# A change to a kernel

A Trainium2 kernel in raw Bass. Each change is traced through the code before it is run; then its result is given, and at the end why.

## The kernel

This version passes the check below.

~~~python
from contextlib import ExitStack
import concourse.bass as bass
from concourse import mybir
F32 = mybir.dt.float32
BF16 = mybir.dt.bfloat16
I32 = mybir.dt.int32
U32 = mybir.dt.uint32
ALU = mybir.AluOpType
ACT = mybir.ActivationFunctionType
P = 128
F = 26
K = 32
Q4 = P // K
NB = 2048
BLK = 2 * P
BLOCKS = NB // BLK
TILES = NB // P
OCT = 4
H = 128
D1, D2, DC = 512, 256, 16
C, X, Y = 0, 10, 18
GROUPS = ((C, X), (X, Y), (Y, F))
ARRIVAL = ((X, Y), (Y, F), (C, X))
def place(segs, c):
    out = []
    for s in segs:
        out.append((c,) + s)
        c += (s[1] - s[0]) * (s[3] - s[2])
    return out, c
SEG_XY, C_ONE = place([(X, Y, Y, F)], F)
SEG_IN, NQ = place([(l, l + 1, l, hi) for lo, hi in GROUPS for l in range(lo, hi)], C_ONE + 1)
LO0, HI0 = X, C_ONE
LO1, HI1 = C_ONE, NQ
R0, R1 = HI0 - LO0, HI1 - LO1
NF = F - X
N0 = 1 + X
N1 = 1 + F
GJ = P // NF
S_0, S_1 = 0, N0
S_AB = N0 + N1
NS = S_AB + 2
V1_C = 0
V1_X = V1_C + X * F
V1_Y = V1_X + (Y - X) * (F - X)
V1_U = V1_Y + (F - Y) ** 2
V1W = V1_U + 1
DPARTS = "hhmmlh"
WPARTS = "hmhmhl"
assert R0 <= P and R1 <= P and N0 * Q4 * 8 <= 512 and N1 * Q4 * 4 <= 512 and V1W <= 512
def weight_scale(np):
    w = np.zeros((P, NS), np.float32)
    w[NF:R0, S_0:S_0 + N0] = 1.0
    w[0, S_1 + 1:S_1 + N1] = 1.0
    for c, l, _, _, hi in SEG_IN:
        lo = next(a for a, b in GROUPS if b == hi)
        for m in range(l, hi):
            r = c - LO1 + m - l
            w[r, S_1] = 0.5 if l == m else 1.0
            for j in range(F):
                if not lo <= j < m:
                    w[r, S_1 + 1 + j] = 1.0 / {1: 6, 2: 2, 3: 1}[len({l, m, j})]
    w[:GJ * NF, S_AB] = 1.0
    w[:(X - GJ) * NF, S_AB + 1] = 1.0
    return w
def dlrm_program(nc, ids, tables, dense_t, w1, w2t, b1, b2, wt1, bt1, wt2, bt2, wt3, scale, ident, out):
    with ExitStack() as ctx:
        def sb(name, shape, dt=F32):
            return ctx.enter_context(nc.sbuf_tensor(name + "_sb", shape, dt))
        def sem(name):
            return ctx.enter_context(nc.semaphore(name))
        bank = ctx.enter_context(nc.psum_tensor("bank", [P, 8, 512], F32))
        T_BANK = (0, 1)
        HALF_BANK = (2, 3)
        TOP_BANK = (4, 5)
        Z_BANK = (7, 6)
        T = sb("sums", [P, NS, BLK])
        T0, T1, GA = T[:, S_0:S_0 + N0], T[:, S_1:S_1 + N1], T[:, S_AB:NS]
        SP = T[:, :, P:P + P]
        Q_W = NQ * K
        shared = sb("shared", [P, max(F * V1W, Q_W + NS * H)])
        V1 = shared[:, 0:F * V1W].rearrange("p (j x) -> p j x", x=V1W)
        V = shared[:, Q_W:Q_W + NS * H].rearrange("p (s h) -> p s h", h=H)
        Q = [sb("products0", [P, NQ, K])[:], shared[:, 0:Q_W].rearrange("p (c b) -> p c b", b=K)]
        BD = [sb(f"blockdiag{u}", [P, K, Q4, N1]) for u in range(2)]
        E = [sb(f"embedding{u}", [P, F * K]) for u in range(2)]
        idx_all = sb("idx_all", [P, NB // P, F], I32)
        idx = [sb(f"idx{u}", [P, F], I32) for u in range(2)]
        w1_sb = sb("w1", [P, F, F])
        w1s = sb("w1_sym", [P, V1W])
        w2_sb = sb("w2", [P, F, H])
        scale_sb = sb("scale", [P, NS])
        ident_sb = sb("ident", [P, P])
        b_sb = sb("cin_bias", [P, 2])
        bk_sb = sb("cin_bias_k", [P, 2])
        dense_parts = sb("dense_parts", [len(DPARTS) * DC, NB], BF16)
        wt1d_parts = sb("w_top1_dense_parts", [len(WPARTS) * DC, D1], BF16)
        wt1_sb = sb("w_top1", [P, 2, D1])
        bt1_sb = sb("b_top1", [P, D1 // P])
        wt2_sb = sb("w_top2", [P, D1 // P, D2])
        bt2_sb = sb("b_top2", [P, D2 // P])
        wt3_sb = sb("w_top3", [P, D2 // P])
        M1, M2 = D1 // P, D2 // P
        top = sb("top_activations", [P, 2 + M1 + M2, BLK])
        z_sb, h1_sb, h2_sb = top[:, 0:2], top[:, 2:2 + M1], top[:, 2 + M1:2 + M1 + M2]
        dense_f32 = top[0:DC].rearrange("p c b -> p (c b)")[:, 0:NB]
        early = Q[0][0:DC].rearrange("p c b -> p (c b)")
        dense_mid = early[:, 0:NB // 2].bitcast(BF16)
        dense_low = early[:, NB // 2:NB].bitcast(BF16)
        wt1d_f32 = early[:, NB:NB + D1]
        wt1d_mid = early[:, NB + D1:NB + D1 + D1 // 2].bitcast(BF16)
        wt1d_low = early[:, NB + D1 + D1 // 2:NB + 2 * D1].bitcast(BF16)
        y_sb = sb("y", [1, BLK])
        s_ids = sem("ids_loaded")
        s_w1load = sem("w1_loaded")
        s_w2load = [sem(f"w2_loaded{n}") for n in range(2)]
        s_cload = sem("constants_loaded")
        s_tload = sem("top_weights_loaded")
        s_zero = sem("blockdiag_zeroed")
        s_dload = sem("dense_loaded")
        s_cast = sem("dense_part_rounded")
        s_rest = sem("dense_rest_ready")
        s_parts = sem("dense_parts_spread")
        s_w1s = sem("w1_sym_ready")
        s_v1 = sem("v1_products_ready")
        s_v1c = [sem("v1_copied_by_act"), sem("v1_copied_by_dve")]
        s_add = sem("weight_sums_step")
        s_vt = sem("weights_transposed")
        s_v = sem("weights_scaled")
        s_bk = sem("cin_bias_ready")
        s_idx = [sem(f"tile_indices_copied{u}") for u in range(2)]
        s_emb = [[sem(f"embeddings_gathered{u}_{n}") for n in range(3)] for u in range(2)]
        s_et = [sem(f"embeddings_transposed{u}") for u in range(2)]
        s_q0 = [sem(f"rows0_operands_ready{u}") for u in range(2)]
        s_q1 = [sem(f"rows1_operands_ready{u}") for u in range(2)]
        s_p0 = sem("octet_rows0_ready")
        s_p1 = [sem(f"half_rows1_ready{u}") for u in range(2)]
        s_e0 = [sem(f"rows0_copied{r}") for r in range(2)]
        s_e1 = [sem(f"rows1_copied{k}") for k in range(2)]
        s_gab = sem("gram_ab_moved")
        s_z2 = sem("z2_ready")
        s_z1 = sem("z1_ready")
        s_zc = sem("z_copied")
        s_h1 = sem("h1_ready")
        s_h1c = sem("h1_copied")
        s_h2 = sem("h2_ready")
        s_h2c = sem("h2_copied")
        s_y = sem("y_ready")
        s_yc = sem("y_copied")
        s_out = sem("y_stored")
        FREE = 1
        HALVES = 2 * OCT
        SLABS = [*range(S_1 + 1), *range(S_AB, NS), *range(S_1 + 1, S_AB)]
        QUADS = -(-NS // 4)
        W_BANKS = 6
        COLS = (slice(0, P), slice(P, BLK))
        block = ctx.enter_context(nc.Block())
        @block.sync
        def _(sp):
            sp.dma_start(w1_sb[:], w1).then_inc(s_w1load, 16)
            sp.dma_start(w1s[:, V1W - 1:V1W], b1).then_inc(s_w1load, 16)
            sp.dma_start(w2_sb[:, 0:6, :], w2t[:, 0:6, :]).then_inc(s_w2load[0], 16)
            sp.dma_start(w2_sb[:, 6:F, :], w2t[:, 6:F, :]).then_inc(s_w2load[1], 16)
            for dst, src in ((scale_sb[:], scale), (ident_sb[:], ident), (b_sb[:, 0:1], b1), (b_sb[:, 1:2], b2)):
                sp.dma_start(dst, src).then_inc(s_cload, 16)
            sp.dma_start(dense_f32, dense_t).then_inc(s_dload, 16)
            sp.dma_start(wt1d_f32, wt1[2 * H:2 * H + DC]).then_inc(s_dload, 16)
            for dst, src in ((wt1_sb[:], wt1[0:2 * H].rearrange("(c p) n -> p c n", p=P)),
                             (wt2_sb[:], wt2.rearrange("(c p) n -> p c n", p=P)),
                             (bt1_sb[:], bt1), (bt2_sb[:], bt2), (wt3_sb[:], wt3)):
                sp.dma_start(dst, src).then_inc(s_tload, 16)
            sp.wait_ge(s_cast, 6)
            for parts, dst, src in ((DPARTS, dense_parts, {"h": dense_parts[0:DC], "m": dense_mid, "l": dense_low}),
                                    (WPARTS, wt1d_parts, {"h": wt1d_parts[0:DC], "m": wt1d_mid, "l": wt1d_low})):
                for n in range(1, len(parts)):
                    sp.dma_start(dst[n * DC:(n + 1) * DC, :], src[parts[n]]).then_inc(s_parts, 16)
            y_tiles = out.rearrange("(t b) o -> t o b", b=P)
            def spread_gram(t, u):
                for r in range(2):
                    sp.wait_ge(s_e0[r], OCT // 2 * (t + 1) + FREE)
                for j in range(X):
                    r = j % GJ * NF
                    sp.dma_start(GA[r:r + NF, j // GJ, COLS[u]], T0[0:NF, 1 + j, COLS[u]]).then_inc(s_gab, 16)
            def store(t, u):
                sp.wait_ge(s_yc, t + 1)
                sp.dma_start(y_tiles[t], y_sb[:, COLS[u]]).then_inc(s_out, 16)
            spread_gram(0, 0)
            spread_gram(1, 1)
            store(0, 0)
            with sp.Fori(1, BLOCKS) as g:
                for u in range(2):
                    spread_gram(2 * g + u, u)
                    store(2 * g + u - 1, 1 - u)
            store(TILES - 1, 1)
            sp.wait_ge(s_out, 16 * (TILES + FREE))
        @block.gpsimd
        def _(pool):
            pool.wait_ge(s_ids, 16)
            with pool.Fori(0, BLOCKS) as g:
                for u in range(2):
                    pool.wait_ge(s_et[u], 3 * g + FREE)
                    pool.tensor_copy(idx[u][:], idx_all[:, 2 * g + u, :]).then_inc(s_idx[u], 1)
                    pool.wait_ge(s_idx[u], g + 1)
                    pool.nop(nofuse=True)
                    for n, (lo, hi) in enumerate(ARRIVAL):
                        for f in range(lo, hi):
                            pool.indirect_dma_start(
                                out=E[u][:, f * K:(f + 1) * K], out_offset=None, in_=tables[f],
                                in_offset=bass.IndirectOffsetOnAxis(ap=idx[u][:, f:f + 1].bitcast(U32), axis=0),
                            ).then_inc(s_emb[u][n], 16)
        @block.tensor
        def _(pe):
            pe.wait_ge(s_w1load, 32)
            pe.wait_ge(s_w1s, 1)
            for j in range(F):
                if j in (0, 6):
                    pe.wait_ge(s_w2load[j // 6], 16)
                if j >= 8:
                    pe.wait_ge(s_v1c[j % 2], (j - 8) // 2 + 1)
                pe.matmul(bank[:, j % 8, 0:V1W], w2_sb[:, j, :], w1s[:], start=True, stop=True).then_inc(s_v1, 1)
            for k in range(2):
                pe.wait_ge(s_v1c[k], F // 2)
            for u in range(2):
                pe.sem_inc(s_p1[u], FREE)
            def weight_transposes():
                pe.wait_ge(s_add, 4)
                pe.wait_ge(s_cload, 16 * 4)
                for k in range(2):
                    pe.wait_ge(s_e0[k], OCT // 2 + FREE)
                    pe.wait_ge(s_e1[k], OCT + FREE)
                for i in range(QUADS):
                    if i >= W_BANKS:
                        pe.wait_ge(s_v, 4 * (i - W_BANKS + 1))
                    for n, s in enumerate(SLABS[4 * i:4 * i + 4]):
                        mm = pe.transpose(bank[:, i % W_BANKS, n * H:(n + 1) * H], SP[:, s, :], ident_sb[:])
                    mm.then_inc(s_vt, 1)
            def rows0_sums(g, u, t):
                pe.wait_ge(s_q0[u], g + 1)
                for o in range(OCT):
                    r = o % 2
                    pe.wait_ge(s_e0[r], OCT // 2 * t + o // 2 + FREE)
                    for b in range(8):
                        mm = pe.matmul(bank[0:R0, T_BANK[r], b * Q4 * N0:(b + 1) * Q4 * N0],
                                       Q[u][:, LO0:HI0, 8 * o + b], BD[u][:, 8 * o + b, :, 0:N0],
                                       start=True, stop=True)
                    mm.then_inc(s_p0, 1)
            def rows1_sums(g, u, t, octets):
                if octets[0] == 0:
                    pe.wait_ge(s_q1[u], g + 1)
                for o in octets:
                    for k in range(2):
                        pe.wait_ge(s_e1[k], OCT * t + o + FREE)
                        for b in range(4):
                            mm = pe.matmul(bank[0:R1, HALF_BANK[k], b * Q4 * N1:(b + 1) * Q4 * N1],
                                           Q[u][:, LO1:HI1, 8 * o + 4 * k + b],
                                           BD[u][:, 8 * o + 4 * k + b, :, 0:N1], start=True, stop=True)
                        mm.then_inc(s_p1[u], 1)
            def z_sums(t, u, first=False):
                z1, z2 = (bank[:, Z_BANK[k], 0:P] for k in range(2))
                pe.wait_ge(s_zc, 2 * t + FREE)
                for r in range(2):
                    pe.wait_ge(s_e0[r], OCT // 2 * (t + 1) + FREE)
                if first:
                    pe.wait_ge(s_v, SLABS.index(S_1 + 1))
                for s in range(1, N0):
                    pe.matmul(z2, V[0:R0, S_0 + s, :], T0[0:R0, s, COLS[u]], start=(s == 1), stop=False)
                pe.matmul(z1, V[0:R0, S_0, :], T0[0:R0, 0, COLS[u]], start=True, stop=False)
                pe.wait_ge(s_gab, 16 * X * (t + 1))
                for c, rows in enumerate((GJ * NF, (X - GJ) * NF)):
                    pe.matmul(z1, V[0:rows, S_AB + c, :], GA[0:rows, c, COLS[u]], start=False, stop=False)
                for k in range(2):
                    pe.wait_ge(s_e1[k], OCT * (t + 1) + FREE)
                pe.matmul(z1, V[0:R1, S_1, :], T1[0:R1, 0, COLS[u]], start=False, stop=True).then_inc(s_z1, 1)
                for s in range(1, N1):
                    if first and s % 4 == 1:
                        pe.wait_ge(s_v, min(SLABS.index(S_1 + s) + 4, NS))
                    mm = pe.matmul(z2, V[0:R1, S_1 + s, :], T1[0:R1, s, COLS[u]], start=False, stop=(s == N1 - 1))
                mm.then_inc(s_z2, 1)
            def top1(t, u, first=False):
                if not first:
                    pe.wait_ge(s_yc, t)
                pe.wait_ge(s_zc, 2 * (t + 1) + FREE)
                for c in range(M1):
                    n = slice(c * P, (c + 1) * P)
                    h = bank[:, TOP_BANK[c % 2], 0:P]
                    if c >= 2:
                        pe.wait_ge(s_h1c, M1 * t + c - 1)
                    pe.matmul(h, wt1_sb[:, 0, n], z_sb[:, 0, COLS[u]], start=True, stop=False)
                    pe.matmul(h, wt1_sb[:, 1, n], z_sb[:, 1, COLS[u]], start=False, stop=False)
                    pe.matmul(h, wt1d_parts[:, n], dense_parts[:, bass.ds(P * t, P)],
                              start=False, stop=True).then_inc(s_h1, 1)
            def top2(t, u):
                pe.wait_ge(s_h1c, M1 * (t + 1))
                for c in range(M2):
                    for k in range(M1):
                        mm = pe.matmul(bank[:, TOP_BANK[c], 0:P], wt2_sb[:, k, c * P:(c + 1) * P],
                                       h1_sb[:, k, COLS[u]], start=(k == 0), stop=(k == M1 - 1))
                    mm.then_inc(s_h2, 1)
            def top3(t, u):
                pe.wait_ge(s_h2c, M2 * (t + 1))
                for k in range(M2):
                    mm = pe.matmul(bank[0:1, TOP_BANK[0], 0:P], wt3_sb[:, k:k + 1], h2_sb[:, k, COLS[u]],
                                   start=(k == 0), stop=(k == M2 - 1))
                mm.then_inc(s_y, 1)
            def tile(g, u, first=False):
                t = 2 * g + u
                rows0_sums(g, u, t)
                top1(t - 1, 1 - u, first)
                rows1_sums(g, u, t, (0, 1))
                top2(t - 1, 1 - u)
                rows1_sums(g, u, t, (2, 3))
                top3(t - 1, 1 - u)
                z_sums(t, u)
            rows0_sums(0, 0, 0)
            rows1_sums(0, 0, 0, range(OCT))
            weight_transposes()
            z_sums(0, 0, first=True)
            pe.wait_ge(s_tload, 16 * 5)
            pe.wait_ge(s_parts, 16 * 10)
            tile(0, 1, first=True)
            with pe.Fori(1, BLOCKS) as g:
                tile(g, 0)
                tile(g, 1)
            top1(TILES - 1, 1)
            top2(TILES - 1, 1)
            top3(TILES - 1, 1)
        @block.scalar
        def _(act):
            act.dma_start(idx_all[:], ids.rearrange("(t p) f -> p t f", p=P)).then_inc(s_ids, 16)
            def round_parts(n):
                if n == 0:
                    act.wait_ge(s_dload, 32)
                else:
                    act.wait_ge(s_rest, 2 * n)
                act.activation((dense_parts[0:DC, :], dense_mid, dense_low)[n], dense_f32, ACT.Copy).then_inc(s_cast, 1)
                act.activation((wt1d_parts[0:DC, :], wt1d_mid, wt1d_low)[n], wt1d_f32, ACT.Copy).then_inc(s_cast, 1)
            act.sem_inc(s_out, 16 * FREE)
            act.sem_inc(s_zc, FREE)
            for r in range(2):
                act.sem_inc(s_e0[r], FREE)
                act.sem_inc(s_e1[r], FREE)
            for u in range(2):
                ins = act.memzero(BD[u][:])
            ins.then_inc(s_zero, 1)
            for j in range(0, F, 2):
                act.wait_ge(s_v1, j + 1)
                act.activation(V1[:, j, :], bank[:, j % 8, 0:V1W], ACT.Copy).then_inc(s_v1c[0], 1)
                if j in (6, 12, 18):
                    round_parts(j // 6 - 1)
            T0o = T0.rearrange("p j (u q o b) -> p u o j q b", u=2, q=Q4, o=OCT)
            T1o = T1.rearrange("p j (u q o k b) -> p u o k j q b", u=2, q=Q4, o=OCT, k=2)
            def copy_rows0(t, u):
                for o in range(OCT):
                    r = o % 2
                    act.wait_ge(s_p0, OCT * t + o + 1)
                    act.activation(T0o[0:R0, u, o],
                                   bank[0:R0, T_BANK[r], 0:8 * Q4 * N0].rearrange("p (b q j) -> p j q b", b=8, q=Q4),
                                   ACT.Copy).then_inc(s_e0[r], 1)
            def copy_rows1(g, u, octets):
                for o in octets:
                    for k in range(2):
                        act.wait_ge(s_p1[u], HALVES * g + 2 * o + k + 1 + FREE)
                        act.activation(T1o[0:R1, u, o, k],
                                       bank[0:R1, HALF_BANK[k], 0:4 * Q4 * N1].rearrange(
                                           "p (b q j) -> p j q b", b=4, q=Q4),
                                       ACT.Copy).then_inc(s_e1[k], 1)
            def copy_z(t, u):
                for k, ready in ((0, s_z1), (1, s_z2)):
                    act.wait_ge(ready, t + 1)
                    act.activation(z_sb[:, k, COLS[u]], bank[:, Z_BANK[k], 0:P], ACT.Identity,
                                   bias=bk_sb[:, k:k + 1]).then_inc(s_zc, 1)
            def copy_h1(t, u):
                for c in range(M1):
                    act.wait_ge(s_h1, M1 * t + c + 1)
                    act.activation(h1_sb[:, c, COLS[u]], bank[:, TOP_BANK[c % 2], 0:P], ACT.Relu,
                                   bias=bt1_sb[:, c:c + 1]).then_inc(s_h1c, 1)
            def copy_h2(t, u):
                for c in range(M2):
                    act.wait_ge(s_h2, M2 * t + c + 1)
                    act.activation(h2_sb[:, c, COLS[u]], bank[:, TOP_BANK[c], 0:P], ACT.Relu,
                                   bias=bt2_sb[:, c:c + 1]).then_inc(s_h2c, 1)
            def copy_y(t, u):
                act.wait_ge(s_out, 16 * (t + FREE))
                act.wait_ge(s_y, t + 1)
                act.activation(y_sb[:, COLS[u]], bank[0:1, TOP_BANK[0], 0:P], ACT.Copy).then_inc(s_yc, 1)
            def tile(g, u):
                t = 2 * g + u
                copy_rows0(t, u)
                copy_h1(t - 1, 1 - u)
                copy_rows1(g, u, (0, 1))
                copy_h2(t - 1, 1 - u)
                copy_rows1(g, u, (2, 3))
                copy_y(t - 1, 1 - u)
                copy_z(t, u)
            copy_rows0(0, 0)
            copy_rows1(0, 0, range(OCT))
            act.wait_ge(s_add, 4)
            act.wait_ge(s_cload, 16 * 4)
            for i, s in enumerate(SLABS):
                if i % 4 == 0:
                    act.wait_ge(s_vt, i // 4 + 1)
                act.activation(V[:, s, :], bank[:, i // 4 % W_BANKS, i % 4 * H:(i % 4 + 1) * H], ACT.Copy,
                               scale=scale_sb[:, s:s + 1]).then_inc(s_v, 1)
            act.wait_ge(s_tload, 16 * 5)
            act.mul(bk_sb[:], b_sb[:], float(K)).then_inc(s_bk, 1)
            act.wait_ge(s_bk, 1)
            act.wait_ge(s_parts, 16 * 10)
            copy_z(0, 0)
            tile(0, 1)
            with act.Fori(1, BLOCKS) as g:
                tile(g, 0)
                tile(g, 1)
            copy_h1(TILES - 1, 1)
            copy_h2(TILES - 1, 1)
            copy_y(TILES - 1, 1)
        @block.vector
        def _(dve):
            for u in range(2):
                dve.sem_inc(s_et[u], FREE)
            def pairs(t, j0, j1, l0, l1, m0, m1):
                lo = min(l0, m0)
                at, first, rows = ((V1_C, C, X), (V1_X, X, Y - X), (V1_Y, Y, F - Y))[(lo >= X) + (lo >= Y)]
                width = F - first
                v = t[:, :, at:at + rows * width].rearrange("p j (l m) -> p j l m", m=width)
                if l1 <= first + rows and m0 >= first:
                    return v[:, j0:j1, l0 - first:l1 - first, m0 - first:m1 - first]
                assert m1 <= first + rows and l0 >= first
                return v[:, j0:j1, m0 - first:m1 - first, l0 - first:l1 - first].rearrange("p j m l -> p j l m")
            def less_part(n):
                dve.wait_ge(s_cast, 2 * n + 2)
                dve.tensor_tensor(dense_f32, dense_f32, (dense_parts[0:DC, :], dense_mid)[n],
                                  ALU.subtract).then_inc(s_rest, 1)
                dve.tensor_tensor(wt1d_f32, wt1d_f32, (wt1d_parts[0:DC, :], wt1d_mid)[n],
                                  ALU.subtract).then_inc(s_rest, 1)
            w1v = w1s[:].unsqueeze(1)
            turned = w1_sb[:].rearrange("p m l -> p l m")
            dve.wait_ge(s_w1load, 32)
            for l0, l1 in GROUPS:
                ins = dve.tensor_tensor(pairs(w1v, 0, 1, l0, l1, l0, F).squeeze(1), w1_sb[:, l0:l1, l0:F],
                                        turned[:, l0:l1, l0:F], ALU.add)
            ins.then_inc(s_w1s, 1)
            dve.memset(SP, 0.0).then_inc(s_add, 1)
            dve.wait_ge(s_zero, 1)
            for u in range(2):
                for q in range(Q4):
                    dve.memset(BD[u][q * K:(q + 1) * K, :, q, 0:1], 1.0)
            for j in range(1, F, 2):
                dve.wait_ge(s_v1, j + 1)
                dve.tensor_copy(V1[:, j, :], bank[:, j % 8, 0:V1W]).then_inc(s_v1c[1], 1)
                if j in (9, 15):
                    less_part(j // 6 - 1)
            def tile_operands(g, u):
                dve.wait_ge(s_p1[u], HALVES * g + FREE)
                for n, (lo, hi) in enumerate(ARRIVAL):
                    dve.wait_ge(s_emb[u][n], 16 * (hi - lo) * (g + 1))
                    dve.transpose(Q[u][:, lo:hi, :].rearrange("p i b -> p (i b)"),
                                  E[u][:, lo * K:hi * K]).then_inc(s_et[u], 1)
                    dve.wait_ge(s_et[u], 3 * g + n + 1 + FREE)
                    for q in range(Q4):
                        rows = slice(q * K, (q + 1) * K)
                        ins = dve.tensor_copy(BD[u][rows, :, q, 1 + lo:1 + hi],
                                              Q[u][rows, lo:hi, :].rearrange("p i b -> p b i"))
                    if n == 2:
                        ins.then_inc(s_q0[u], 1)
                    segs = [seg for seg in SEG_IN if seg[4] == hi] + (SEG_XY if n == 1 else [])
                    for c, l0, l1, m0, m1 in segs:
                        L, M = l1 - l0, m1 - m0
                        ins = dve.tensor_tensor(
                            Q[u][:, c:c + L * M, :].rearrange("p (l m) b -> p l m b", l=L),
                            Q[u][:, l0:l1, :].unsqueeze(2).broadcast_to([P, L, M, K]),
                            Q[u][:, m0:m1, :].unsqueeze(1).broadcast_to([P, L, M, K]), ALU.mult)
                ins.then_inc(s_q1[u], 1)
            dve.wait_ge(s_parts, 16 * 10)
            dve.memset(Q[0][:, C_ONE, :], 1.0)
            tile_operands(0, 0)
            for k in range(2):
                dve.wait_ge(s_v1c[k], F // 2)
            dve.wait_ge(s_add, 1)
            dve.wait_ge(s_w1s, 1)
            parts = [(S_0 + 1, LO0, C, X, seg) for seg in SEG_XY]
            for seg in SEG_IN:
                l = seg[1]
                cuts = (C, F) if l < X else (C, X, F) if l < Y else (C, X, Y, F)
                parts += [(S_1 + 1, LO1, j0, j1, seg) for j0, j1 in zip(cuts, cuts[1:])]
            def target(s0, c0, j0, j1, seg):
                c, l0, l1, m0, m1 = seg
                n = (l1 - l0) * (m1 - m0)
                return SP[:, s0 + j0:s0 + j1, c - c0:c - c0 + n].rearrange("p j (l m) -> p j l m", l=l1 - l0)
            for s0, c0, j0, j1, seg in parts:
                _, l0, l1, m0, m1 = seg
                ins = dve.tensor_tensor(target(s0, c0, j0, j1, seg), pairs(V1, j0, j1, l0, l1, m0, m1),
                                        pairs(V1, m0, m1, l0, l1, j0, j1).rearrange("p m l j -> p j l m"), ALU.add)
            ins.then_inc(s_add, 1)
            dve.wait_ge(s_add, 2)
            for s0, c0, j0, j1, seg in parts:
                _, l0, l1, m0, m1 = seg
                ins = dve.tensor_tensor(target(s0, c0, j0, j1, seg), target(s0, c0, j0, j1, seg),
                                        pairs(V1, l0, l1, m0, m1, j0, j1).rearrange("p l m j -> p j l m"), ALU.add)
            ins.then_inc(s_add, 1)
            dve.tensor_copy(SP[:, S_1 + 1:S_1 + 1 + F, C_ONE - LO1], V1[:, :, V1_U])
            for s, c0, segs in ((S_0, LO0, SEG_XY), (S_1, LO1, SEG_IN)):
                for c, l0, l1, m0, m1 in segs:
                    n = (l1 - l0) * (m1 - m0)
                    dve.tensor_copy(SP[:, s:s + 1, c - c0:c - c0 + n].rearrange("p s (l m) -> p s l m", l=l1 - l0),
                                    pairs(w1v, 0, 1, l0, l1, m0, m1))
            for c, (ja, jb) in enumerate(((0, GJ), (GJ, X))):
                ins = dve.tensor_copy(
                    SP[:, S_AB + c:S_AB + c + 1, 0:(jb - ja) * NF].rearrange("p s (j i) -> p s j i", i=NF),
                    pairs(w1v, 0, 1, ja, jb, X, F))
            ins.then_inc(s_add, 1)
            dve.wait_ge(s_add, 4)
            dve.memset(Q[1][:, C_ONE, :], 1.0)
            tile_operands(0, 1)
            with dve.Fori(1, BLOCKS) as g:
                tile_operands(g, 0)
                tile_operands(g, 1)
def kernel(**inputs):
    import numpy as np
    import concourse.bacc as bacc
    from concourse import mybir
    from concourse.bass_utils import run_bass_kernel_spmd as run
    nc = bacc.Bacc("TRN2", target_bir_lowering=False, num_devices=1)
    arrays = {}
    def given(name, a):
        arrays[name] = np.ascontiguousarray(a)
        return nc.dram_tensor(name, arrays[name].shape, mybir.dt.from_np(arrays[name].dtype),
                              kind="ExternalInput").ap()
    args = [
        given("ids", inputs["ids"]),
        [given(f"tbl_{f}", inputs[f"tbl_{f}"]) for f in range(F)],
        given("dense_t", np.asarray(inputs["dense_ctx"]).T),
        given("w1", inputs["L0_rec_W1"]),
        given("w2t", np.asarray(inputs["L0_rec_W2"]).transpose(1, 2, 0)),
        given("b1", np.asarray(inputs["L0_rec_b1"]).reshape(H, 1)),
        given("b2", np.asarray(inputs["L0_rec_b2"]).reshape(H, 1)),
        given("w_top1_in", inputs["W_top1"]),
        given("b_top1_in", np.asarray(inputs["b_top1"]).reshape(D1 // P, P).T),
        given("w_top2_in", inputs["W_top2"]),
        given("b_top2_in", np.asarray(inputs["b_top2"]).reshape(D2 // P, P).T),
        given("w_top3_in", np.asarray(inputs["W_top3"]).reshape(D2 // P, P).T),
        given("weight_scale", weight_scale(np)),
        given("identity", np.eye(P, dtype=np.float32)),
    ]
    out = nc.dram_tensor("y_out", (NB, 1), F32, kind="ExternalOutput").ap()
    dlrm_program(nc, *args, out)
    return run(nc, [arrays], core_ids=[0]).results[0]["y_out"]
~~~

## The check

Each version is built for the chip and then run in the instruction-level simulator with its race detector on. The run must end, and the outputs must be finite and agree with the reference within bounds. A version can fail by a data race, a semaphore race, a deadlock, NaN or inf, wrong values, a read of memory that it has not written, or a refusal by the build. The simulator fills memory that was never written with NaN and refuses most reads of bytes that still belong to an earlier tile.

## Change 1, to the kernel above

~~~diff
--- before.py
+++ after.py
@@ -47,6 +47,17 @@
 DPARTS = "hhmmlh"
 WPARTS = "hmhmhl"
 assert R0 <= P and R1 <= P and N0 * Q4 * 8 <= 512 and N1 * Q4 * 4 <= 512 and V1W <= 512
+LOOKUP, LR = {1: 1000, 5: 1000, 9: 1250}, 125
+CHUNK0 = {}
+LCH = 0
+for _f, _rows in LOOKUP.items():
+    CHUNK0[_f] = LCH
+    LCH += _rows // LR
+NL, PARTS = len(LOOKUP), 3
+def chunks_of(f):
+    return range(CHUNK0[f], CHUNK0[f] + LOOKUP[f] // LR)
+def row_numbers(np):
+    return np.concatenate([np.arange(rows).reshape(LR, rows // LR) for rows in LOOKUP.values()], 1).astype(np.int32)
 def weight_scale(np):
     w = np.zeros((P, NS), np.float32)
     w[NF:R0, S_0:S_0 + N0] = 1.0
@@ -62,7 +73,7 @@
     w[:GJ * NF, S_AB] = 1.0
     w[:(X - GJ) * NF, S_AB + 1] = 1.0
     return w
-def dlrm_program(nc, ids, tables, dense_t, w1, w2t, b1, b2, wt1, bt1, wt2, bt2, wt3, scale, ident, out):
+def dlrm_program(nc, ids, ids_lookup, rows, tables, dense_t, w1, w2t, b1, b2, wt1, bt1, wt2, bt2, wt3, scale, ident, out):
     with ExitStack() as ctx:
         def sb(name, shape, dt=F32):
             return ctx.enter_context(nc.sbuf_tensor(name + "_sb", shape, dt))
@@ -72,7 +83,8 @@
         T_BANK = (0, 1)
         HALF_BANK = (2, 3)
         TOP_BANK = (4, 5)
-        Z_BANK = (7, 6)
+        LOOKUP_BANK = 6
+        Z_BANK = 7
         T = sb("sums", [P, NS, BLK])
         T0, T1, GA = T[:, S_0:S_0 + N0], T[:, S_1:S_1 + N1], T[:, S_AB:NS]
         SP = T[:, :, P:P + P]
@@ -110,6 +122,12 @@
         wt1d_mid = early[:, NB + D1:NB + D1 + D1 // 2].bitcast(BF16)
         wt1d_low = early[:, NB + D1 + D1 // 2:NB + 2 * D1].bitcast(BF16)
         y_sb = sb("y", [1, BLK])
+        rows_sb = sb("row_numbers", [LR, LCH], I32)
+        table_parts = sb("table_parts", [LR, LCH, PARTS, K], BF16)
+        ids_sb = [sb(f"lookup_ids{u}", [LR, NL, P], I32) for u in range(2)]
+        one_hot = sb("one_hot", [LR, LCH, P], BF16)
+        at = NB + 2 * D1
+        table_f32 = Q[0][0:LR].rearrange("p c b -> p (c b)")[:, at:at + LCH * K].rearrange("p (c k) -> p c k", k=K)
         s_ids = sem("ids_loaded")
         s_w1load = sem("w1_loaded")
         s_w2load = [sem(f"w2_loaded{n}") for n in range(2)]
@@ -117,6 +135,10 @@
         s_tload = sem("top_weights_loaded")
         s_zero = sem("blockdiag_zeroed")
         s_dload = sem("dense_loaded")
+        s_lids = [sem(f"lookup_ids_loaded{u}") for u in range(2)]
+        s_hot = sem("one_hot_ready")
+        s_look = sem("lookup_ready")
+        s_lrow = sem("lookup_rows_copied")
         s_cast = sem("dense_part_rounded")
         s_rest = sem("dense_rest_ready")
         s_parts = sem("dense_parts_spread")
@@ -137,8 +159,7 @@
         s_e0 = [sem(f"rows0_copied{r}") for r in range(2)]
         s_e1 = [sem(f"rows1_copied{k}") for k in range(2)]
         s_gab = sem("gram_ab_moved")
-        s_z2 = sem("z2_ready")
-        s_z1 = sem("z1_ready")
+        s_z = sem("z_ready")
         s_zc = sem("z_copied")
         s_h1 = sem("h1_ready")
         s_h1c = sem("h1_copied")
@@ -153,6 +174,8 @@
         QUADS = -(-NS // 4)
         W_BANKS = 6
         COLS = (slice(0, P), slice(P, BLK))
+        def gathered(lo, hi):
+            return [f for f in range(lo, hi) if f not in LOOKUP]
         block = ctx.enter_context(nc.Block())
         @block.sync
         def _(sp):
@@ -160,15 +183,24 @@
             sp.dma_start(w1s[:, V1W - 1:V1W], b1).then_inc(s_w1load, 16)
             sp.dma_start(w2_sb[:, 0:6, :], w2t[:, 0:6, :]).then_inc(s_w2load[0], 16)
             sp.dma_start(w2_sb[:, 6:F, :], w2t[:, 6:F, :]).then_inc(s_w2load[1], 16)
+            def load_lookup_ids(t, u):
+                sp.dma_start(ids_sb[u][:], ids_lookup[:, bass.ds(P * t, P)].unsqueeze(0).broadcast_to([LR, NL, P])
+                             ).then_inc(s_lids[u], 16)
+            load_lookup_ids(0, 0)
+            sp.dma_start(rows_sb[:], rows).then_inc(s_dload, 16)
+            for f in LOOKUP:
+                sp.dma_start(table_f32[:, chunks_of(f)[0]:chunks_of(f)[-1] + 1],
+                             tables[f].rearrange("(p c) k -> p c k", p=LR)).then_inc(s_dload, 16)
+            sp.dma_start(dense_f32, dense_t).then_inc(s_dload, 16)
+            sp.dma_start(wt1d_f32, wt1[2 * H:2 * H + DC]).then_inc(s_dload, 16)
+            load_lookup_ids(1, 1)
             for dst, src in ((scale_sb[:], scale), (ident_sb[:], ident), (b_sb[:, 0:1], b1), (b_sb[:, 1:2], b2)):
                 sp.dma_start(dst, src).then_inc(s_cload, 16)
-            sp.dma_start(dense_f32, dense_t).then_inc(s_dload, 16)
-            sp.dma_start(wt1d_f32, wt1[2 * H:2 * H + DC]).then_inc(s_dload, 16)
             for dst, src in ((wt1_sb[:], wt1[0:2 * H].rearrange("(c p) n -> p c n", p=P)),
                              (wt2_sb[:], wt2.rearrange("(c p) n -> p c n", p=P)),
                              (bt1_sb[:], bt1), (bt2_sb[:], bt2), (wt3_sb[:], wt3)):
                 sp.dma_start(dst, src).then_inc(s_tload, 16)
-            sp.wait_ge(s_cast, 6)
+            sp.wait_ge(s_cast, 9)
             for parts, dst, src in ((DPARTS, dense_parts, {"h": dense_parts[0:DC], "m": dense_mid, "l": dense_low}),
                                     (WPARTS, wt1d_parts, {"h": wt1d_parts[0:DC], "m": wt1d_mid, "l": wt1d_low})):
                 for n in range(1, len(parts)):
@@ -183,13 +215,20 @@
             def store(t, u):
                 sp.wait_ge(s_yc, t + 1)
                 sp.dma_start(y_tiles[t], y_sb[:, COLS[u]]).then_inc(s_out, 16)
+            def tile(g, u, last=False):
+                t = 2 * g + u
+                spread_gram(t, u)
+                if not last:
+                    sp.wait_ge(s_hot, NL * t)
+                    load_lookup_ids(t + 1, 1 - u)
+                store(t - 1, 1 - u)
             spread_gram(0, 0)
-            spread_gram(1, 1)
-            store(0, 0)
-            with sp.Fori(1, BLOCKS) as g:
-                for u in range(2):
-                    spread_gram(2 * g + u, u)
-                    store(2 * g + u - 1, 1 - u)
+            tile(0, 1)
+            with sp.Fori(1, BLOCKS - 1) as g:
+                tile(g, 0)
+                tile(g, 1)
+            tile(BLOCKS - 1, 0)
+            tile(BLOCKS - 1, 1, last=True)
             store(TILES - 1, 1)
             sp.wait_ge(s_out, 16 * (TILES + FREE))
         @block.gpsimd
@@ -202,7 +241,7 @@
                     pool.wait_ge(s_idx[u], g + 1)
                     pool.nop(nofuse=True)
                     for n, (lo, hi) in enumerate(ARRIVAL):
-                        for f in range(lo, hi):
+                        for f in gathered(lo, hi):
                             pool.indirect_dma_start(
                                 out=E[u][:, f * K:(f + 1) * K], out_offset=None, in_=tables[f],
                                 in_offset=bass.IndirectOffsetOnAxis(ap=idx[u][:, f:f + 1].bitcast(U32), axis=0),
@@ -254,8 +293,18 @@
                                            Q[u][:, LO1:HI1, 8 * o + 4 * k + b],
                                            BD[u][:, 8 * o + 4 * k + b, :, 0:N1], start=True, stop=True)
                         mm.then_inc(s_p1[u], 1)
+            def lookup(t, first=False):
+                if not first:
+                    pe.wait_ge(s_lrow, t)
+                for i, f in enumerate(LOOKUP):
+                    pe.wait_ge(s_hot, NL * t + i + 1)
+                    for c in chunks_of(f):
+                        mm = pe.matmul(bank[:, LOOKUP_BANK, i * PARTS * K:(i + 1) * PARTS * K], one_hot[:, c, :],
+                                       table_parts[:, c].rearrange("p s k -> p (s k)"),
+                                       start=(c == chunks_of(f)[0]), stop=(c == chunks_of(f)[-1]))
+                mm.then_inc(s_look, 1)
             def z_sums(t, u, first=False):
-                z1, z2 = (bank[:, Z_BANK[k], 0:P] for k in range(2))
+                z1, z2 = (bank[:, Z_BANK, k * P:(k + 1) * P] for k in range(2))
                 pe.wait_ge(s_zc, 2 * t + FREE)
                 for r in range(2):
                     pe.wait_ge(s_e0[r], OCT // 2 * (t + 1) + FREE)
@@ -263,18 +312,18 @@
                     pe.wait_ge(s_v, SLABS.index(S_1 + 1))
                 for s in range(1, N0):
                     pe.matmul(z2, V[0:R0, S_0 + s, :], T0[0:R0, s, COLS[u]], start=(s == 1), stop=False)
-                pe.matmul(z1, V[0:R0, S_0, :], T0[0:R0, 0, COLS[u]], start=True, stop=False)
-                pe.wait_ge(s_gab, 16 * X * (t + 1))
-                for c, rows in enumerate((GJ * NF, (X - GJ) * NF)):
-                    pe.matmul(z1, V[0:rows, S_AB + c, :], GA[0:rows, c, COLS[u]], start=False, stop=False)
                 for k in range(2):
                     pe.wait_ge(s_e1[k], OCT * (t + 1) + FREE)
-                pe.matmul(z1, V[0:R1, S_1, :], T1[0:R1, 0, COLS[u]], start=False, stop=True).then_inc(s_z1, 1)
                 for s in range(1, N1):
                     if first and s % 4 == 1:
                         pe.wait_ge(s_v, min(SLABS.index(S_1 + s) + 4, NS))
-                    mm = pe.matmul(z2, V[0:R1, S_1 + s, :], T1[0:R1, s, COLS[u]], start=False, stop=(s == N1 - 1))
-                mm.then_inc(s_z2, 1)
+                    pe.matmul(z2, V[0:R1, S_1 + s, :], T1[0:R1, s, COLS[u]], start=False, stop=(s == N1 - 1))
+                pe.matmul(z1, V[0:R0, S_0, :], T0[0:R0, 0, COLS[u]], start=True, stop=False)
+                pe.matmul(z1, V[0:R1, S_1, :], T1[0:R1, 0, COLS[u]], start=False, stop=False)
+                pe.wait_ge(s_gab, 16 * X * (t + 1))
+                for c, rows in enumerate((GJ * NF, (X - GJ) * NF)):
+                    mm = pe.matmul(z1, V[0:rows, S_AB + c, :], GA[0:rows, c, COLS[u]], start=False, stop=(c == 1))
+                mm.then_inc(s_z, 1)
             def top1(t, u, first=False):
                 if not first:
                     pe.wait_ge(s_yc, t)
@@ -301,25 +350,32 @@
                     mm = pe.matmul(bank[0:1, TOP_BANK[0], 0:P], wt3_sb[:, k:k + 1], h2_sb[:, k, COLS[u]],
                                    start=(k == 0), stop=(k == M2 - 1))
                 mm.then_inc(s_y, 1)
-            def tile(g, u, first=False):
+            def tile(g, u, first=False, last=False):
                 t = 2 * g + u
                 rows0_sums(g, u, t)
                 top1(t - 1, 1 - u, first)
                 rows1_sums(g, u, t, (0, 1))
                 top2(t - 1, 1 - u)
                 rows1_sums(g, u, t, (2, 3))
+                if not last:
+                    lookup(t + 1)
                 top3(t - 1, 1 - u)
                 z_sums(t, u)
+            pe.wait_ge(s_cast, 9)
+            lookup(0, first=True)
             rows0_sums(0, 0, 0)
             rows1_sums(0, 0, 0, range(OCT))
+            lookup(1)
             weight_transposes()
             z_sums(0, 0, first=True)
             pe.wait_ge(s_tload, 16 * 5)
             pe.wait_ge(s_parts, 16 * 10)
             tile(0, 1, first=True)
-            with pe.Fori(1, BLOCKS) as g:
+            with pe.Fori(1, BLOCKS - 1) as g:
                 tile(g, 0)
                 tile(g, 1)
+            tile(BLOCKS - 1, 0)
+            tile(BLOCKS - 1, 1, last=True)
             top1(TILES - 1, 1)
             top2(TILES - 1, 1)
             top3(TILES - 1, 1)
@@ -328,11 +384,12 @@
             act.dma_start(idx_all[:], ids.rearrange("(t p) f -> p t f", p=P)).then_inc(s_ids, 16)
             def round_parts(n):
                 if n == 0:
-                    act.wait_ge(s_dload, 32)
+                    act.wait_ge(s_dload, 16 * (3 + NL))
                 else:
-                    act.wait_ge(s_rest, 2 * n)
+                    act.wait_ge(s_rest, 3 * n)
                 act.activation((dense_parts[0:DC, :], dense_mid, dense_low)[n], dense_f32, ACT.Copy).then_inc(s_cast, 1)
                 act.activation((wt1d_parts[0:DC, :], wt1d_mid, wt1d_low)[n], wt1d_f32, ACT.Copy).then_inc(s_cast, 1)
+                act.activation(table_parts[:, :, n, :], table_f32, ACT.Copy).then_inc(s_cast, 1)
             act.sem_inc(s_out, 16 * FREE)
             act.sem_inc(s_zc, FREE)
             for r in range(2):
@@ -364,9 +421,9 @@
                                            "p (b q j) -> p j q b", b=4, q=Q4),
                                        ACT.Copy).then_inc(s_e1[k], 1)
             def copy_z(t, u):
-                for k, ready in ((0, s_z1), (1, s_z2)):
-                    act.wait_ge(ready, t + 1)
-                    act.activation(z_sb[:, k, COLS[u]], bank[:, Z_BANK[k], 0:P], ACT.Identity,
+                act.wait_ge(s_z, t + 1)
+                for k in range(2):
+                    act.activation(z_sb[:, k, COLS[u]], bank[:, Z_BANK, k * P:(k + 1) * P], ACT.Identity,
                                    bias=bk_sb[:, k:k + 1]).then_inc(s_zc, 1)
             def copy_h1(t, u):
                 for c in range(M1):
@@ -426,11 +483,22 @@
                 assert m1 <= first + rows and l0 >= first
                 return v[:, j0:j1, m0 - first:m1 - first, l0 - first:l1 - first].rearrange("p j m l -> p j l m")
             def less_part(n):
-                dve.wait_ge(s_cast, 2 * n + 2)
-                dve.tensor_tensor(dense_f32, dense_f32, (dense_parts[0:DC, :], dense_mid)[n],
-                                  ALU.subtract).then_inc(s_rest, 1)
-                dve.tensor_tensor(wt1d_f32, wt1d_f32, (wt1d_parts[0:DC, :], wt1d_mid)[n],
-                                  ALU.subtract).then_inc(s_rest, 1)
+                dve.wait_ge(s_cast, 3 * n + 3)
+                for rest, part in ((dense_f32, (dense_parts[0:DC, :], dense_mid)[n]),
+                                   (wt1d_f32, (wt1d_parts[0:DC, :], wt1d_mid)[n]),
+                                   (table_f32, table_parts[:, :, n, :])):
+                    dve.tensor_tensor(rest, rest, part, ALU.subtract).then_inc(s_rest, 1)
+            def one_hot_columns(g, u, f):
+                i, n = list(LOOKUP).index(f), len(chunks_of(f))
+                chunks = slice(CHUNK0[f], CHUNK0[f] + n)
+                dve.wait_ge(s_lids[u], 16 * (g + 1))
+                dve.tensor_tensor(one_hot[:, chunks, :], ids_sb[u][:, i:i + 1, :].broadcast_to([LR, n, P]),
+                                  rows_sb[:, chunks].unsqueeze(2).broadcast_to([LR, n, P]),
+                                  ALU.is_equal).then_inc(s_hot, 1)
+            def lookup_columns(g, u):
+                dve.wait_ge(s_look, 2 * g + u)
+                for f in LOOKUP:
+                    one_hot_columns(g, u, f)
             w1v = w1s[:].unsqueeze(1)
             turned = w1_sb[:].rearrange("p m l -> p l m")
             dve.wait_ge(s_w1load, 32)
@@ -443,15 +511,26 @@
             for u in range(2):
                 for q in range(Q4):
                     dve.memset(BD[u][q * K:(q + 1) * K, :, q, 0:1], 1.0)
+            dve.wait_ge(s_dload, 16 * (3 + NL))
             for j in range(1, F, 2):
                 dve.wait_ge(s_v1, j + 1)
                 dve.tensor_copy(V1[:, j, :], bank[:, j % 8, 0:V1W]).then_inc(s_v1c[1], 1)
                 if j in (9, 15):
                     less_part(j // 6 - 1)
+                if j in (11, 17, 19):
+                    one_hot_columns(0, 0, tuple(LOOKUP)[(11, 17, 19).index(j)])
             def tile_operands(g, u):
+                dve.wait_ge(s_look, 2 * g + u + 1)
+                for i, f in enumerate(LOOKUP):
+                    ins = dve.tensor_reduce(
+                        E[u][:, f * K:(f + 1) * K],
+                        bank[:, LOOKUP_BANK, i * PARTS * K:(i + 1) * PARTS * K].rearrange("p (s k) -> p k s", k=K),
+                        mybir.AxisListType.X, ALU.add)
+                ins.then_inc(s_lrow, 1)
+                dve.wait_ge(s_lrow, 2 * g + u + 1)
                 dve.wait_ge(s_p1[u], HALVES * g + FREE)
                 for n, (lo, hi) in enumerate(ARRIVAL):
-                    dve.wait_ge(s_emb[u][n], 16 * (hi - lo) * (g + 1))
+                    dve.wait_ge(s_emb[u][n], 16 * len(gathered(lo, hi)) * (g + 1))
                     dve.transpose(Q[u][:, lo:hi, :].rearrange("p i b -> p (i b)"),
                                   E[u][:, lo * K:hi * K]).then_inc(s_et[u], 1)
                     dve.wait_ge(s_et[u], 3 * g + n + 1 + FREE)
@@ -509,10 +588,12 @@
             ins.then_inc(s_add, 1)
             dve.wait_ge(s_add, 4)
             dve.memset(Q[1][:, C_ONE, :], 1.0)
+            lookup_columns(0, 1)
             tile_operands(0, 1)
             with dve.Fori(1, BLOCKS) as g:
-                tile_operands(g, 0)
-                tile_operands(g, 1)
+                for u in range(2):
+                    lookup_columns(g, u)
+                    tile_operands(g, u)
 def kernel(**inputs):
     import numpy as np
     import concourse.bacc as bacc
@@ -526,6 +607,8 @@
                               kind="ExternalInput").ap()
     args = [
         given("ids", inputs["ids"]),
+        given("ids_lookup", np.asarray(inputs["ids"]).T[list(LOOKUP)]),
+        given("row_number", row_numbers(np)),
         [given(f"tbl_{f}", inputs[f"tbl_{f}"]) for f in range(F)],
         given("dense_t", np.asarray(inputs["dense_ctx"]).T),
         given("w1", inputs["L0_rec_W1"]),
~~~

### Trace

1. Hunks in order.
   - New constants LOOKUP, LR=125, `CHUNK0`, `LCH`, `chunks_of`, `row_numbers`; `dlrm_program` gains two arguments.
   - LOOKUP_BANK 6 is new and Z_BANK becomes the single bank 7.
   - New SBUF: `rows_sb`, `table_parts`, `ids_sb`, `one_hot`. `table_f32` is a view in Q[0].
   - New semaphores `s_lids`, `s_hot`, `s_look`, `s_lrow`; `s_z` replaces `s_z1` and `s_z2`.
   - SP: new loads, the `s_cast` wait goes to 9, the tile loop is re-peeled.
   - Pool skips tables 1, 5, 9.
   - PE: `lookup`, reordered `z_sums`, re-peeled loop.
   - ACT: a third part per rounding, a single wait in `copy_z`.
   - DVE: residuals, one-hot columns, `tensor_reduce` into E.
   - Host inputs.

2. Shapes. LCH = 8+8+10 = 26. C_ONE = 26+64 = 90 and NQ = 91+55+36+36 = 218, so Q[0] has 6976 columns. `at` = 2048+1024 = 3072 and the view ends at 3072+832 = 3904. The last `early` view ends at 3072, so nothing overlaps and the view fits.

3. Space, in bytes per partition.
   - Old: T 40960, shared 12096*4 = 48384, products0 27904, BD 27648, E 6656, idx_all 1664, idx 208, w1 2704, w1s 1812, w2 13312, scale and ident 672, biases 16, dense parts 4096, wt1d parts 1024, wt1 4096, bt1 16, wt2 4096, bt2 and wt3 16, top 8192, y 1024. The sum is 194500.
   - New: 104 + 4992 + 3072 + 6656 = 14824. The total is 209324.
   - The Trainium skill gives about 208 KiB usable, 212992 bytes. About 3668 remain; small alignment padding over some thirty tensors does not use that up.

4. Are the initial loads counted right? `s_dload` gets rows 1, tables 3, dense 1, wt1d 1: six DMAs, 96. ACT and DVE both wait `16 * (3 + NL)` = 96, the full total, so no partial count can satisfy it.

5. Could the rounding chain stall the V1 loop? ACT rounds after j=6, 12, 18; DVE subtracts after j=9, 15.
   - `less_part(0)` waits `s_cast` 3, which ACT gives after j=6. Round 1 waits `s_rest` 3.
   - `less_part(1)` waits `s_cast` 6, given after ACT j=12. Round 2 waits `s_rest` 6, from DVE j=15.
   - PE at j=15 needs only `s_v1c[1]` 4, the DVE copy of j=7; at j=20 it needs the ACT copy of j=12, which precedes round 1.
   No cycle. In-place subtraction follows ACT's read through `s_cast`, and ACT's next read follows through `s_rest`.

6. Can Q[0] be overwritten while `table_f32` is still in use? Apart from the in-place subtractions of step 5, DVE writes Q[0] only after `dve.wait_ge(s_parts, 16 * 10)`. SP issues those ten DMAs after `sp.wait_ge(s_cast, 9)`, so ACT's last read of the view is complete.

7. Lookup values. Row p*8+c (p*10+c for table 9) sits at partition p, chunk c, matching `reshape(LR, rows // LR)`. Integers at this size are exact in fp32. The matmul gives out[batch, s*32+k] with columns 0..287 in one bank. Three bf16 parts times an exact 0/1 sum back to the fp32 row; `"p (s k) -> p k s"` puts s innermost for the reduce. Host ids `.T[[1,5,9]]` give [3, 2048], and the order is that of `enumerate(LOOKUP)`. Table row counts come from unprinted inputs; the rearrange implies those stated.

8. Do the three `start` groups in bank 6 spoil one another? The skill's PSUM page says `first_mm` clears written bits over the bank, not data. Each group runs to its end before the next starts, so no partial sum is lost. The same question arises for z in bank 7: z2 now finishes all 36 matmuls (10 and 26) before z1's `start=True`, and z1's four then run on without another start. The old interleaving would have failed in one bank; the reorder removes that.

9. Bank 6 handovers. V1 uses banks 0..7, but PE waits both `s_v1c` at 13 before `lookup(0)`. `lookup(t)` overwrites after `s_lrow` t; DVE reduces after `s_look` t+1. Weight transposes use banks 0..5. For bank 7, `z_sums` waits `s_zc` 2t+1, and ACT reads both halves after `s_z` t+1, carried by the last matmul; PE completes matmuls in order.

10. The z waits. In the first pass `s_v` >= 14 covers slabs 0..11 and S_AB; the loop waits 18, 22, ... 40 for the others. T1 is read after the `s_e1` waits, GA after `s_gab`. Next spread into GA for t+2 waits on `s_e0`, which ACT raises only after its `copy_z(t)`; that waited for `s_z`. Ordered.

11. `one_hot` is a single buffer. DVE rewrites it for t after `s_look` >= t, i.e. `lookup(t-1)` complete; PE reads table i after `s_hot` 3t+i+1. First use needs no wait. Tile 1: `s_look` 1, then `s_hot` 4..6; tile 15: `s_look` 15, `s_hot` 46..48.

12. `ids_sb`. Loads 0 and 1 are in the prologue. SP tile t loads t+1 after `s_hot` 3t, so tile t-1, the last user of that slot, has been compared. At t=1 that is 3; at t=14 it is 42, loading 15; t=15 loads none. Each slot has its own semaphore, and its next increment follows DVE's previous wait. 5-way DMA completion is met by the full 16.

13. Is there a cycle among SP, PE, DVE in the steady state? PE in tile 1 reaches `lookup(2)` needing ids 2. SP sends them after `spread_gram(1, 1)`, which needs only rows0 of tile 1, already copied, and before `store(0, 0)`, which needs `top3` after the lookup. DVE operands for tile 1 finish before, since rows1 used them; then `lookup_columns(1, 0)` needs `s_look` 2, satisfied by `lookup(1)`. In the prologue, `lookup(1)` waits DVE past `s_add` 4, which the transposes right after it wait for anyway. Tile 8 repeats the pattern, and at tile 15 `last` omits both the load and the lookup. Fori ranges 1..6 plus the two peeled tiles give 16 on SP and PE, matching 1..7 on ACT and DVE.

14. E. Gathers and reduces write separate 32-column slices. The reduce overwrites after DVE's own waits on `s_et` for the earlier tile; transposes read after `s_lrow`. Counts are 8, 8, 7 gathers, matching `len(gathered(lo, hi))`.

15. Operand legality. `tensor_reduce` has one PSUM input and fp32 SBUF output; the compare has two SBUF inputs from partition 0. Contraction over 125 partitions initialises every operand row that is read. The broadcast DMA source may repeat, and its destination names each element once.

16. Weighing: no fault stands. The riskiest access is `lookup(t)` reusing `one_hot` and bank 6, closed by `dve.wait_ge(s_look, 2 * g + u)` and `pe.wait_ge(s_lrow, t)`. The remaining doubt is the narrow SBUF margin and unseen builder limits. The forecast is a pass.

Verdict before the run: it passes the check (chance of passing: 84 in 100).

### Result

The version passed the check.

## Why change 1 passed

A near version deadlocked:

~~~text
DeadlockException: Deadlock detected!
simulate(): machine quiescent with 46 timeline(s) still parked — deadlock:
  core 0 I-109: parked on SemWait { wait: SyncWait { sync_type: semaphore, id: 153, ant_name: Some("y_copied"), wait_mode: sem_ge_imm, wait_value: Some(1), wait_reg: None }, receive_overhead_ns: 0 }
  core 0 I-1832: parked on SemWait { wait: SyncWait { sync_type: semaphore, id: 152, ant_name: Some("y_ready"), wait_mode: sem_ge_imm, wait_value: Some(1), wait_reg: None }, receive_overhead_ns: 8 }
[cut]
~~~

From that version to this one:

~~~diff
--- before.py
+++ after.py
@@ -216,13 +216,18 @@
                 sp.wait_ge(s_yc, t + 1)
                 sp.dma_start(y_tiles[t], y_sb[:, COLS[u]]).then_inc(s_out, 16)
+            def tile(g, u, last=False):
+                t = 2 * g + u
+                spread_gram(t, u)
+                if not last:
+                    sp.wait_ge(s_hot, NL * t)
+                    load_lookup_ids(t + 1, 1 - u)
+                store(t - 1, 1 - u)
             spread_gram(0, 0)
-            spread_gram(1, 1)
-            store(0, 0)
-            with sp.Fori(1, BLOCKS) as g:
-                for u in range(2):
-                    sp.wait_ge(s_hot, NL * (2 * g + u - 1))
-                    load_lookup_ids(2 * g + u, u)
-                    spread_gram(2 * g + u, u)
-                    store(2 * g + u - 1, 1 - u)
+            tile(0, 1)
+            with sp.Fori(1, BLOCKS - 1) as g:
+                tile(g, 0)
+                tile(g, 1)
+            tile(BLOCKS - 1, 0)
+            tile(BLOCKS - 1, 1, last=True)
             store(TILES - 1, 1)
             sp.wait_ge(s_out, 16 * (TILES + FREE))
~~~

The tightest place is where SP sends the ids for the next lookup. PE's `tile` issues `lookup(t + 1)` before `top3(t - 1, 1 - u)`. In tile 1, `lookup(2)` needs `s_hot` 7, so DVE must run `lookup_columns(1, 0)`, which waits for `s_lids[0]` 32, the second load into that slot.

The new SP `tile` puts `load_lookup_ids(t + 1, 1 - u)` before `store(t - 1, 1 - u)`. Its own waits are already reachable: `spread_gram(1, 1)` needs rows0 of tile 1, issued earlier on PE, and `sp.wait_ge(s_hot, NL * t)` needs 3, from tile 0.

The near version ran `store(0, 0)` first and loaded the ids for tile 2 only inside the loop. That store waits for `s_yc` 1, `copy_y` waits for `s_y` 1, and `top3(0, 0)` stands behind `lookup(2)` on PE. The ring is SP, ACT, PE, DVE, SP. The message shows two of its waits: I-109 on "y_copied" for 1, likely the store, and I-1832 on "y_ready" for 1, likely `copy_y`. The DVE and PE waits are not in the printed part.

The rule comes from the code: an in-order queue must not hold a load behind a wait whose producer needs that load.

On a chip. No chip run of this version is shown, and a pass in the simulator leaves that open.

The trace in hindsight. The forecast was right. Step 13 decided it: it placed the load "before `store(0, 0)`, which needs `top3` after the lookup", exactly the order in which the near version differs.

One false step, in a detail. Step 13 says "Fori ranges 1..6 plus the two peeled tiles give 16"; those give 12 + 2 = 14, and tiles 0 and 1 before the loop make 16. The match with 1..7 on ACT and DVE stands.

Step 16 names `one_hot` and bank 6 as the riskiest access; steps 9 and 11 close both soundly.

Step 7 rested on unprinted table row counts, and step 3 on a margin of 3668 bytes less unseen padding. The pass settles both for this build and these inputs.

To carry over. When a change prefetches data for the next trip on an in-order queue that also waits for a late result of the previous trip, check whether that result is issued behind the consumer of the prefetch. If so, the prefetch must come before that wait.
